# A change to a kernel

A Trainium2 kernel in raw Bass. Each change is traced through the code before it is run; then its result is given, and at the end why.

## The kernel

This version passes the check below. Parts that the changes do not touch are left out, as marked.

~~~python
from contextlib import ExitStack
import concourse.bass as bass
from concourse import mybir
ALU = mybir.AluOpType
ACT = mybir.ActivationFunctionType
AX = mybir.AxisListType
F32 = mybir.dt.float32
F32R = mybir.dt.float32r
BF16 = mybir.dt.bfloat16
I32 = mybir.dt.int32
P = 128
T = 512
# ... lines 13 to 15 left out
BETA_EPS = 1e-6
MASKED = -1e30
def raw(ap):
    return ap.bitcast(F32)
def two_block_kernel(nc, x_in, W_in, conv_w, conv_b, W_g, b_g, forget_base, W_out,
# ... lines 21 to 23 left out
    N, _, D = x_in.shape
    HR = W_out.shape[1]
    C2 = HR // 2
    TAPS = conv_w.shape[2]
# ... lines 28 to 30 left out
    NQ, _, DH = Wq.shape
    K0, K1 = 4, 2
    NB = N * J
    SCALE = float(D) ** -0.5
    assert D == P and I0 == 2 * P and I1 == 2 * P and T == x_in.shape[1]
    root = ExitStack()
    scope = [root]
    def sb(name, shape, dt=F32):
        return scope[-1].enter_context(nc.sbuf_tensor(name, shape, dt))
    def ps(name, shape, dt=F32):
        return scope[-1].enter_context(nc.psum_tensor(name, shape, dt))
    def sem(name):
# ... lines 43 to 48 stand in the diff
        return nc.tensor.matmul(dst, w_lo, m_hi, start=False, stop=stop)
    with root:
        xres = sb("xres", [P, NB, D])
        x_hi = sb("x_hi", [P, N * T], F32R)
        x_lo = sb("x_lo", [P, N * T], F32R)
        yT = sb("yT", [P, N * T])
        gT = sb("gT", [P, N * T], F32R)
        ident = sb("ident", [P, P])
        sel = sb("sel", [P, E0, P], F32R)
        s_const0 = sem("const_zeroed")
# ... lines 59 to 62 left out
        with scope[-1], nc.Block() as block:
            @block.sync
            def _(sp):
                for n in range(N):
                    sp.dma_start(xres[:, n * J:(n + 1) * J, :],
                                 x_in[n].rearrange("(j p) d -> p j d", p=P)).then_inc(s_xload, 16)
                sp.wait_ge(s_xload, 16 * N)
# ... lines 70 to 84 left out
        def norm_and_route(tag, E, K, router_load, router_transposed, bias_load):
            scope.append(ExitStack())
            with scope[-1]:
# ... lines 88 to 90 left out
                xn = sb(tag + "xn", [P, 2, J, D])
# ... lines 92 to 121 left out
                s_hi = sem(tag + "x_hi_ready")
# ... lines 123 to 129 left out
                with nc.Block() as block:
# ... lines 131 to 141 left out
                    def _(dve):
# ... lines 143 to 148 left out
                        nc.vector.tensor_scalar(rstd[:], mv[:, :, 1], LN_EPS, None, ALU.add).then_inc(s_var, 1)
# ... lines 150 to 159 left out
                        nc.vector.tensor_tensor(rw_lo[:, 0:E], rw[:, 0:E], raw(rw_hi[:, 0:E]),
                                                ALU.subtract).then_inc(s_rwh, 1)
# ... lines 162 to 164 left out
                        for n in range(N):
                            if n >= 2:
                                dve.wait_ge(s_tr, n - 1)
                            for j in range(J):
                                k = n * J + j
                                nc.vector.tensor_scalar(xn[:, n % 2, j, :], xres[:, k, :], mv[:, k, 0:1],
                                                        rstd[:, k:k + 1], ALU.subtract,
                                                        ALU.mult).then_inc(s_xn, 1)
                            if n >= 1:
                                dve.wait_ge(s_hi, n)
                                nc.vector.tensor_tensor(x_lo[:, (n - 1) * T:n * T], p_x[:, (n - 1) % 2, :],
                                                        raw(x_hi[:, (n - 1) * T:n * T]),
                                                        ALU.subtract).then_inc(s_lo, 1)
                        dve.wait_ge(s_hi, N)
                        nc.vector.tensor_tensor(x_lo[:, (N - 1) * T:N * T], p_x[:, (N - 1) % 2, :],
                                                raw(x_hi[:, (N - 1) * T:N * T]), ALU.subtract).then_inc(s_lo, 1)
# ... lines 181 to 188 left out
                        if bias_load is not None:
                            dve.wait_ge(s_rb, 16)
                            chain(nc.vector.tensor_tensor(lg[:, :, 0:E], p_lg[:, :, 0:E],
                                                          rb[:, 0:E].unsqueeze(1).broadcast_to([P, NB, E]), ALU.add))
# ... lines 193 to 195 left out
                        chain(nc.vector.tensor_tensor(lg[:, :, 0:E], lg[:, :, 0:E], over_experts(mx[:]), ALU.subtract))
                        dve.wait_ge(s_exp, 1)
                        chain(nc.vector.tensor_reduce(out=sm[:], in_=pr[:, :, 0:E], op=ALU.add, axis=AX.X))
                        chain(nc.vector.reciprocal(sm[:], sm[:]))
                        chain(nc.vector.tensor_tensor(pr[:, :, 0:E], pr[:, :, 0:E], over_experts(sm[:]), ALU.mult))
# ... lines 201 to 212 left out
                        chain(nc.vector.tensor_tensor(pr[:, :, 0:E], pr[:, :, 0:E], cut[:, :, 0:E], ALU.mult))
                        chain(nc.vector.tensor_reduce(out=sm[:], in_=pr[:, :, 0:E], op=ALU.add, axis=AX.X))
                        chain(nc.vector.reciprocal(sm[:], sm[:]))
                        chain(nc.vector.tensor_tensor(pr[:, :, 0:E], pr[:, :, 0:E], over_experts(sm[:]), ALU.mult))
                        chain(nc.vector.memset(c2[:], 0.0))
                        chain(nc.vector.tensor_copy(c_hi[:, :, 0:E], pr[:, :, 0:E]))
                        chain(nc.vector.tensor_copy(c2[:, :, 0:E], raw(c_hi[:, :, 0:E])))
                        nc.vector.tensor_tensor(c2[:, :, 16:16 + E], pr[:, :, 0:E], raw(c_hi[:, :, 0:E]),
                                                ALU.subtract).then_inc(s_c2, 1)
                    @block.scalar
                    def _(act):
                        act.wait_ge(s_var, 1)
                        nc.scalar.activation(rstd[:], rstd[:], ACT.Sqrt).then_inc(s_std, 1)
                        for n in range(N):
                            act.wait_ge(s_tr, n + 1)
                            nc.scalar.activation(x_hi[:, n * T:(n + 1) * T], p_x[:, n % 2, :],
                                                 ACT.Copy).then_inc(s_hi, 1)
                        act.wait_ge(s_rt, 3)
                        nc.scalar.activation(pr[:, :, 0:E], lg[:, :, 0:E], ACT.Exp).then_inc(s_exp, 1)
                        for n in range(N):
                            act.wait_ge(s_gt, n + 1)
                            nc.scalar.activation(gT[:, n * T:(n + 1) * T], p_g[:, n % 2, :],
                                                 ACT.Copy).then_inc(s_gc, 1)
                    @block.tensor
                    def _(pe):
# ... lines 238 to 240 left out
                        for n in range(N):
# ... lines 242 to 249 left out
                        for k in range(NB):
                            if k % J == 0:
                                pe.wait_ge(s_lo, k // J + 1)
                            last = mm3(p_lg[:, k, 0:E], x_hi[:, k * P:(k + 1) * P], x_lo[:, k * P:(k + 1) * P],
# ... lines 254 to 256 left out
                        for n in range(N):
# ... lines 258 to 263 left out
            scope.pop()
        norm_and_route("a_", E0, K0, router_w, False,
                       router_b.rearrange("(a e) -> a e", a=1).broadcast_to([P, E0]))
        scope.append(ExitStack())
        with scope[-1]:
            win_raw = sb("win_raw", [C2, 4, D])
            wg_raw = sb("wg_raw", [C2, 4, HR])
            wout_raw = sb("wout_raw", [D, HR])
            win_hi = sb("win_hi", [D, 4, C2], F32R)
# ... lines 273 to 280 stand in the diff
            fb = sb("fb", [C2, 2])
# ... lines 282 to 301 stand in the diff
            p_i = ps("p_i", [P, 2, T])
            s_ld = sem("r_weights_loaded")
            s_wt = sem("r_weights_transposed")
            s_wh = sem("r_weights_high")
            s_wl = sem("r_weights_low")
            s_small = sem("r_small_step")
            s_sp = sem("r_softplus_step")
            pad = TAPS - 1
            with nc.Block() as block:
                @block.sync
                def _(sp):
# ... lines 313 to 316 left out
                    with nc.allow_non_contiguous_dma(reason="a few hundred bias values"):
                        sp.dma_start(cb[:], conv_b.rearrange("(c p) -> p c", p=C2)).then_inc(s_ld, 16)
                        sp.dma_start(bg[:], b_g.rearrange("(c p) -> p c", p=C2)).then_inc(s_ld, 16)
# ... lines 320 to 322 left out
                def _(pe):
                    pe.wait_ge(s_ld, 7 * 16)
                    for c in range(4):
                        last = nc.tensor.transpose(p_gate[:, 0, c * C2:(c + 1) * C2], win_raw[:, c, :],
                                                   ident[0:C2, 0:C2])
                    last.then_inc(s_wt, 1)
                    for hc in range(2):
                        for gc in range(4):
                            last = nc.tensor.transpose(p_f[0:C2, hc, gc * C2:(gc + 1) * C2],
                                                       wg_raw[:, gc, hc * C2:(hc + 1) * C2], ident[0:C2, 0:C2])
                    last.then_inc(s_wt, 1)
                    for hc in range(2):
                        last = nc.tensor.transpose(p_i[0:C2, 0, hc * P:(hc + 1) * P],
                                                   wout_raw[:, hc * C2:(hc + 1) * C2], ident[:])
                    last.then_inc(s_wt, 1)
                splits = [
                    (lambda: win_hi[:].rearrange("p a b -> p (a b)"), lambda: win_lo[:].rearrange("p a b -> p (a b)"),
                     lambda: p_gate[:, 0, 0:4 * C2], 1),
                    (lambda: wg_hi[:, 0:4, :].rearrange("p a b -> p (a b)"), lambda: wg_lo[:, 0:4, :].rearrange("p a b -> p (a b)"),
# ... lines 342 to 349 stand in the diff
                    for hi, lo, src, need in splits:
                        act.wait_ge(s_wt, need)
                        nc.scalar.activation(hi(), src(), ACT.Copy).then_inc(s_wh, 1)
                    act.wait_ge(s_ld, 7 * 16)
                    nc.scalar.activation(spt[:], fb[:], ACT.Abs).then_inc(s_sp, 1)
                    act.wait_ge(s_sp, 1)
                    nc.scalar.activation(spt[:], spt[:], ACT.Exp, scale=-1.0).then_inc(s_sp, 1)
                    act.wait_ge(s_sp, 2)
                    nc.scalar.activation(spt[:], spt[:], ACT.Ln, bias=1.0).then_inc(s_sp, 1)
                @block.vector
                def _(dve):
                    for k, (hi, lo, src, need) in enumerate(splits):
                        dve.wait_ge(s_wh, k + 1)
# ... lines 363 to 369 stand in the diff
                    dve.wait_ge(s_small, 1)
# ... lines 371 to 377 stand in the diff
            s_xl = sem("r_conv_low")
            s_fi = sem("r_gates_projected")
            s_tf = sem("r_forget_tanh")
            s_ti = sem("r_input_tanh")
            s_al = sem("r_alpha")
            s_a2 = sem("r_alpha_squared")
            s_be = sem("r_beta")
            s_gl = sem("r_gelu")
# ... lines 386 to 489 stand in the diff
            s_l = sem(tag + "weights_low")
            return s_h, s_l
# ... lines 492 to 503 stand in the diff
                p_gate = ps(tag + "p_gate", [P, 2, T])
                p_acc = ps(tag + "p_acc", [P, T])
                p_tr = ps(tag + "p_tr", [P, T])
                B = 1 if gated else 2
                s_up = sem(tag + "up_done")
                s_h = sem(tag + "activated")
                s_lin = sem(tag + "linear_gated")
                s_g = sem(tag + "gated")
                s_hi = sem(tag + "gated_high")
                s_lo = sem(tag + "gated_low")
                s_dn = sem(tag + "down_done")
                s_ys = sem(tag + "tile_sum")
                s_tr = sem(tag + "tile_transposed")
                s_xr = sem(tag + "residual_added")
                s_out = sem(tag + "stored")
                def blocks(run):
                    run(0, first=True, last=False)
                    yield 1, N - 1
                    run(N - 1, first=False, last=True)
# ... lines 523 to 529 stand in the diff
                            pe.wait_ge(s_g, q + 1)
                            nc.tensor.matmul(p_gate[:, e % 2, :], sel[:, e, :], gT[:, tile_cols(n)],
                                             start=True, stop=True)
                            pe.wait_ge(s_h, q + 1)
                            for c in range(2):
                                last = mm3(p_up[:, e % B, c, :], up_hi[:, e, c, :], up_lo[:, e, c, :], x_h, x_l)
                            last.then_inc(s_up, 1)
                            if gated:
                                pe.wait_ge(s_g, q + 2)
                                for c in range(2):
                                    last = mm3(p_lin[:, 0, c, :], lin_hi[:, e, c, :], lin_lo[:, e, c, :], x_h, x_l)
                                last.then_inc(s_lin, 1)
                        def down(n, e):
                            pe.wait_ge(s_lo, n * E + e + 3)
                            if e == 0:
                                pe.wait_ge(s_ys, n + 1)
                                for k, b in enumerate((b2_hi, b2_lo)):
# ... lines 547 to 554 stand in the diff
                            pe.wait_ge(s_xr, n + 1)
                            for j in range(J):
                                last = nc.tensor.transpose(p_tr[:, j * P:(j + 1) * P], ys[:, j * P:(j + 1) * P],
                                                           ident[:])
# ... lines 559 to 574 stand in the diff
                        with pe.Fori(1, N - 1) as n:
                            tile(n, False, False)
                        tile(N - 1, False, True)
                    @block.scalar
                    def _(act):
                        act.sem_inc(s_h, B)
                        def activate(n, e):
                            q = n * E + e
                            act.wait_ge(s_up, q + 1)
                            act.wait_ge(s_g, q + 1)
                            for c in range(2):
                                last = nc.scalar.activation(h[:, e % 2, c, :], p_up[:, e % B, c, :], act_fn,
                                                            bias=bias_up[:, e, c:c + 1])
                            last.then_inc(s_h, 1)
                        def high(n, e):
# ... lines 590 to 596 stand in the diff
                            for k in range(1, E + 1):
                                if k < E:
                                    activate(n, k)
                                elif not last:
                                    activate(n + 1, 0)
                                high(n, k - 1)
                        tile(0, True, False)
                        with act.Fori(1, N - 1) as n:
                            tile(n, False, False)
                        tile(N - 1, False, True)
                    @block.vector
                    def _(dve):
                        dve.sem_inc(s_g, 2)
                        dve.sem_inc(s_lo, 2)
                        dve.sem_inc(s_ys, 1)
                        dve.sem_inc(s_xr, 1)
                        def gate(n, e):
                            q = n * E + e
                            dve.wait_ge(s_h, q + B + 1)
                            dve.wait_ge(s_lo, q + 1)
                            if not gated:
                                nc.vector.tensor_tensor(g[:, e % 2, :, :], h[:, e % 2, :, :],
                                                        p_gate[:, e % 2, :].unsqueeze(1).broadcast_to([P, 2, T]),
                                                        ALU.mult).then_inc(s_g, 1)
                            else:
                                nc.vector.tensor_tensor(h[:, e % 2, :, :], h[:, e % 2, :, :],
                                                        p_gate[:, e % 2, :].unsqueeze(1).broadcast_to([P, 2, T]),
                                                        ALU.mult).then_inc(s_hg, 1)
                                dve.wait_ge(s_hg, q + 1)
                                dve.wait_ge(s_lin, q + 1)
                                for c in range(2):
                                    last = nc.vector.scalar_tensor_tensor(
                                        out=g[:, e % 2, c, :], in0=p_lin[:, 0, c, :], scalar=bias_lin[:, e, c:c + 1],
                                        in1=h[:, e % 2, c, :], op0=ALU.add, op1=ALU.mult)
                                last.then_inc(s_g, 1)
                        def low(n, e):
# ... lines 633 to 642 stand in the diff
                            dve.wait_ge(s_tr, n + 1)
                            rows = xres[:, bass.ds(n * J, J), :]
                            nc.vector.tensor_tensor(rows, p_tr[:].rearrange("p (j d) -> p j d", j=J), rows,
                                                    ALU.add).then_inc(s_xr, 1)
                        def tile(n, first, last):
                            if first:
                                gate(n, 0)
                            for k in range(1, E + 1):
                                if k < E:
                                    gate(n, k)
# ... lines 653 to 659 stand in the diff
                            if last:
                                tile_sum(n)
                                residual(n)
                        s_hg = s_halfgated
                        tile(0, True, False)
                        with dve.Fori(1, N - 1) as n:
                            tile(n, False, False)
                        tile(N - 1, False, True)
                    if store:
                        @block.sync
                        def _(sp):
                            with sp.Fori(0, N) as n:
                                sp.wait_ge(s_xr, n + 2)
                                sp.dma_start(out[bass.ds(n, 1)].rearrange("a (j p) d -> p (a j) d", p=P),
                                             xres[:, bass.ds(n * J, J), :]).then_inc(s_out, 16)
                            sp.wait_ge(s_out, 16 * N)
            scope.pop()
        s_halfgated = sem("half_gated")
        def split_parts(parts, s_hi, s_lo, block, before=0, s_before=None):
            @block.scalar
            def _(act):
                if s_before is not None:
                    act.wait_ge(s_before, before)
                for hi, lo, src in parts:
                    nc.scalar.activation(hi, src, ACT.Copy).then_inc(s_hi, 1)
            @block.vector
            def _(dve):
                for k, (hi, lo, src) in enumerate(parts):
                    dve.wait_ge(s_hi, k + 1)
                    nc.vector.tensor_tensor(lo, src, raw(hi), ALU.subtract).then_inc(s_lo, 1)
        scope.append(ExitStack())
        with scope[-1]:
# ... lines 692 to 696 left out
            b2_hi = sb("b2_hi", [P, D], F32R)
            b2_lo = sb("b2_lo", [P, D], F32R)
            scope.append(ExitStack())
            with scope[-1]:
# ... lines 701 to 703 left out
                b2_raw = sb("b2_raw", [P, D])
# ... lines 705 to 710 left out
                with nc.Block() as block:
# ... lines 712 to 728 left out
                    def _(act):
                        act.wait_ge(s_ew, 5 * 16)
                        for hi, lo, src in parts:
                            nc.scalar.activation(hi, src, ACT.Copy).then_inc(s_ewh, 1)
                    @block.vector
                    def _(dve):
                        nc.vector.memset(b2_raw[:], 0.0).then_inc(s_b2z, 1)
                        for k, (hi, lo, src) in enumerate(parts):
                            dve.wait_ge(s_ewh, k + 1)
                            nc.vector.tensor_tensor(lo, src, raw(hi), ALU.subtract).then_inc(s_ewl, 1)
# ... lines 739 to 741 left out
            experts("e0_", E0, w1_hi, w1_lo, b1T, None, None, None, w2_hi, w2_lo, b2_hi, b2_lo, ACT.Gelu, False)
# ... lines 743 to 745 left out
        with scope[-1]:
            wq_raw = sb("wq_raw", [D, NQ, DH])
            wk_raw = sb("wk_raw", [D, DH])
            wv_raw = sb("wv_raw", [D, DH])
            wp_raw = sb("wp_raw", [NQ * DH, D])
            bp_col = sb("bp_col", [D, 1])
            wq_rep = sb("wq_rep", [D, NQ // 2, 2, 4, DH])
            wk_rep = sb("wk_rep", [D, 8, DH])
            wv_rep = sb("wv_rep", [D, 8, DH])
            wq_hi = sb("wq_hi", [D, NQ // 2, P], F32R)
            wq_lo = sb("wq_lo", [D, NQ // 2, P], F32R)
            wk_hi = sb("wk_hi", [D, P], F32R)
            wk_lo = sb("wk_lo", [D, P], F32R)
            wv_hi = sb("wv_hi", [D, P], F32R)
            wv_lo = sb("wv_lo", [D, P], F32R)
            wp_hi = sb("wp_hi", [D, P], F32R)
            wp_lo = sb("wp_lo", [D, P], F32R)
# ... lines 763 to 806 left out
            with nc.Block() as block:
                @block.sync
                def _(sp):
# ... lines 810 to 813 left out
                    with nc.allow_non_contiguous_dma(reason="128 bias values"):
# ... lines 815 to 838 left out
                def _(dve):
                    dve.wait_ge(s_al_, 5 * 16)
                    nc.vector.tensor_copy(wq_rep[:].rearrange("p a b c d -> p (a b) c d"),
                                          wq_raw[:].unsqueeze(2).broadcast_to([D, NQ, 4, DH])).then_inc(s_rep, 1)
                    nc.vector.tensor_copy(wk_rep[:], wk_raw[:].unsqueeze(1).broadcast_to([D, 8, DH])).then_inc(s_rep, 1)
                    nc.vector.tensor_copy(wv_rep[:], wv_raw[:].unsqueeze(1).broadcast_to([D, 8, DH])).then_inc(s_rep, 1)
# ... lines 845 to 850 left out
                    nc.vector.tensor_scalar(q_m[:], bit[:, 0:1], -1.0, None, ALU.mult).then_inc(s_bits, 1)
                    nc.vector.tensor_scalar(k_m[:], bit[:, 1:2], -1.0, None, ALU.mult).then_inc(s_bits, 1)
                    nc.vector.memset(raw(kz[:]), 0.0)
# ... lines 854 to 859 left out
                    for k, (hi, lo, src) in enumerate(wparts):
                        dve.wait_ge(s_th, k + 1)
                        nc.vector.tensor_tensor(lo, src, raw(hi), ALU.subtract).then_inc(s_tl, 1)
                @block.scalar
                def _(act):
                    act.wait_ge(s_rep, 3)
                    act.wait_ge(s_al_, 5 * 16)
                    for hi, lo, src in wparts:
                        nc.scalar.activation(hi, src, ACT.Copy).then_inc(s_th, 1)
# ... lines 869 to 888 left out
            with nc.Block() as block:
                @block.tensor
                def _(pe):
                    with pe.Fori(0, N) as n:
# ... lines 893 to 897 left out
                        for w_hi_, w_lo_ in [(wk_hi[:], wk_lo[:])] + \
                                [(wq_hi[:, g, :], wq_lo[:, g, :]) for g in range(NQ // 2)] + [(wv_hi[:], wv_lo[:])]:
                            claim()
                            mm3(p_a[:], w_hi_, w_lo_, x_h, x_l).then_inc(s_pa, 1)
# ... lines 902 to 948 left out
                        mm3(p_a[:], wp_hi[:], wp_lo[:], at_hi[:], at_lo[:]).then_inc(s_yo, 1)
                @block.scalar
                def _(act):
                    act.sem_inc(s_ex, 1)
                    with act.Fori(0, N) as n:
                        act.wait_ge(s_pa, n * (NQ // 2 + 3) + 1)
                        nc.scalar.activation(ktmp[:], p_a[:], ACT.Copy).then_inc(s_pah, 1)
                        for g in range(NQ // 2):
                            act.wait_ge(s_pa, n * (NQ // 2 + 3) + 2 + g)
                            nc.scalar.activation(qtmp[:], p_a[:], ACT.Copy).then_inc(s_pah, 1)
                        for hd in range(NQ):
# ... lines 960 to 962 left out
                            nc.scalar.activation(ex[:, hd % 2, :], p_st[:, 0:1280], ACT.Exp,
                                                 scale=SCALE).then_inc(s_ex, 1)
                @block.vector
                def _(dve):
                    dve.sem_inc(s_pad, 1)
                    dve.sem_inc(s_mx, 1)
                    dve.sem_inc(s_at, 1)
                    with dve.Fori(0, N) as n:
                        dve.wait_ge(s_pah, n * (NQ // 2 + 1) + 1)
                        for half in range(2):
                            r = slice(64 * half, 64 * half + 64)
                            last = nc.vector.scalar_tensor_tensor(out=kz[r, half, :], in0=raw(ktmp[r, :]), scalar=k_m[r, :],
                                                                  in1=p_a[r, :], op0=ALU.mult, op1=ALU.add)
                        last.then_inc(s_pad, 1)
                        for g in range(NQ // 2):
                            dve.wait_ge(s_pah, n * (NQ // 2 + 1) + 2 + g)
                            nc.vector.scalar_tensor_tensor(out=qs[:, g, :], in0=raw(qtmp[:]), scalar=q_m[:],
                                                           in1=p_a[:], op0=ALU.mult, op1=ALU.add).then_inc(s_pad, 1)
# ... lines 981 to 1000 left out
                        nc.vector.tensor_copy(mx2[:, :, 0:NQ], raw(mx_hi[:])).then_inc(s_m2, 1)
                        nc.vector.tensor_tensor(mx2[:, :, NQ:2 * NQ], mxs[:], raw(mx_hi[:]), ALU.subtract).then_inc(s_m2, 1)
# ... lines 1003 to 1005 left out
                        dve.sem_inc(s_pad, 1)
                        for half in range(2):
# ... lines 1008 to 1012 left out
                            nc.vector.tensor_tensor(at[num, :], p_o[num, :], rd[num, :], ALU.mult).then_inc(s_at, 1)
# ... lines 1014 to 1016 left out
                        nc.vector.tensor_tensor(at_lo[:], at[:], raw(at_hi[:]), ALU.subtract).then_inc(s_all, 1)
                        dve.wait_ge(s_yo, n + 1)
                        nc.vector.tensor_scalar(yT[:, tile_cols(n)], p_a[:], bp_col[:], None,
                                                ALU.add).then_inc(s_pad, 1)
        scope.pop()
        scope.append(ExitStack())
        with scope[-1]:
# ... lines 1024 to 1030 left out
            b2b_hi = sb("b2b_hi", [P, D], F32R)
            b2b_lo = sb("b2b_lo", [P, D], F32R)
            scope.append(ExitStack())
            with scope[-1]:
# ... lines 1035 to 1040 left out
                b2b_raw = sb("b2b_raw", [P, D])
# ... lines 1042 to 1044 left out
                s_z = sem("m_zeroed")
# ... lines 1046 to 1054 left out
                with nc.Block() as block:
# ... lines 1056 to 1060 left out
                    def _(sp):
# ... lines 1062 to 1067 left out
                        sp.wait_ge(s_z, 2)
# ... lines 1069 to 1116 left out
                    def _(act):
                        for s in range(12):
                            act.wait_ge(s_w, s + 1)
                            nc.scalar.activation(target(s)[0], p_w[:, s % 4, :, :], ACT.Copy).then_inc(s_wh, 1)
                        act.wait_ge(s_l, NLD * 16)
                        nc.scalar.activation(b2b_hi[:], b2b_raw[:], ACT.Copy).then_inc(s_wh, 1)
                    @block.vector
                    def _(dve):
                        nc.vector.memset(br[:], 0.0).then_inc(s_z, 1)
                        nc.vector.memset(b2b_raw[:], 0.0).then_inc(s_z, 1)
# ... lines 1127 to 1131 left out
                        for s in range(12):
                            dve.wait_ge(s_wh, s + 1)
                            hi, lo = target(s)
                            nc.vector.tensor_tensor(lo, p_w[:, s % 4, :, :], raw(hi), ALU.subtract).then_inc(s_wl, 1)
                        dve.wait_ge(s_wh, 13)
                        nc.vector.tensor_tensor(b2b_lo[:], b2b_raw[:], raw(b2b_hi[:]), ALU.subtract).then_inc(s_wl, 1)
# ... lines 1138 to 1162 left out
~~~

## The check

Each version is built for the chip and then run in the instruction-level simulator with its race detector on. The run must end, and the outputs must be finite and agree with the reference within bounds. A version can fail by a data race, a semaphore race, a deadlock, NaN or inf, wrong values, a read of memory that it has not written, or a refusal by the build. The simulator fills memory that was never written with NaN and refuses most reads of bytes that still belong to an earlier tile. The race detector takes semaphore waits and drains, with what follows from them, as order. Queue order serves between TensorE's matmuls and transposes, except in the row-tile case below; on another engine it does not order a compute instruction's write after an earlier compute instruction's read, whatever the distance. It also counts as data races, when nothing orders them, two engines on one PSUM bank and 32-partition quadrant, reads included; two matmuls from different row tiles of one tiling mode into one bank and quadrant; and two Pool instructions in which different Q7 cores both read or both write the same 16 partitions, the cores being counted from each operand's start partition. A wait on an engine's compute instruction covers its earlier compute instructions. Most reads of SBUF or PSUM bytes last written under another tensor's name are refused, padding included.

## Change 1, to the kernel above

~~~diff
--- before.py
+++ after.py
@@ -43,6 +43,10 @@
         return root.enter_context(nc.semaphore(name))
     def tile_cols(n):
         return bass.ds(n * T, T)
+    def wait_apart(eng, semaphore, value):
+        eng.wait_ge(semaphore, 1)
+        eng.wait_ge(semaphore, value)
+        eng.wait_ge(semaphore, 1)
     def mm3(dst, w_hi, w_lo, m_hi, m_lo, start=True, stop=True):
         nc.tensor.matmul(dst, w_hi, m_hi, start=start, stop=False)
         nc.tensor.matmul(dst, w_hi, m_lo, start=False, stop=False)
@@ -273,8 +277,7 @@
             win_lo = sb("win_lo", [D, 4, C2], F32R)
             wg_hi = sb("wg_hi", [C2, 8, C2], F32R)
             wg_lo = sb("wg_lo", [C2, 8, C2], F32R)
-            wo_hi = sb("wo_hi", [C2, 2, D], F32R)
-            wo_lo = sb("wo_lo", [C2, 2, D], F32R)
+            wo = sb("wo", [C2, 2, D])
             cw = sb("cw", [C2, 2, TAPS])
             cb = sb("cb", [C2, 2])
             bg = sb("bg", [C2, 4])
@@ -282,20 +285,20 @@
             kf = sb("kf", [C2, 2])
             spt = sb("spt", [C2, 2])
             one_eps = sb("one_eps", [C2, 1])
-            xp = sb("xp", [C2, 2, 4 + T])
-            xb = sb("xb", [C2, 2, 2, T])
+            xp = sb("xp", [C2, 4, 4 + T])
+            cv = sb("cv", [C2, 2, T])
+            xb = sb("xb", [C2, 4, T])
             xb_hi = sb("xb_hi", [C2, 2, T], F32R)
             xb_lo = sb("xb_lo", [C2, 2, T], F32R)
             tf = sb("tf", [C2, 2, T])
-            ti = sb("ti", [C2, 2, T])
-            al = sb("al", [C2, 2, T])
+            ti = sb("ti", [C2, 4, T])
+            al = sb("al", [C2, 4, T])
+            sq = sb("sq", [C2, 2, T])
             be = sb("be", [C2, 2, T])
-            gl = sb("gl", [C2, 2, T])
+            gl = sb("gl", [C2, 4, T])
             xs = sb("xs", [C2, 2, T])
             hs = sb("hs", [C2, 2, T])
             z = sb("z", [C2, 2, T])
-            z_hi = sb("z_hi", [C2, 2, T], F32R)
-            z_lo = sb("z_lo", [C2, 2, T], F32R)
             p_gate = ps("p_gate", [P, 2, T])
             p_xb = ps("p_xb", [P, 2, T])
             p_f = ps("p_f", [P, 2, T])
@@ -342,8 +345,6 @@
                      lambda: p_f[0:C2, 0, 0:4 * C2], 2),
                     (lambda: wg_hi[:, 4:8, :].rearrange("p a b -> p (a b)"), lambda: wg_lo[:, 4:8, :].rearrange("p a b -> p (a b)"),
                      lambda: p_f[0:C2, 1, 0:4 * C2], 2),
-                    (lambda: wo_hi[:].rearrange("p a b -> p (a b)"), lambda: wo_lo[:].rearrange("p a b -> p (a b)"),
-                     lambda: p_i[0:C2, 0, 0:2 * P], 3),
                 ]
                 @block.scalar
                 def _(act):
@@ -363,7 +364,9 @@
                         nc.vector.tensor_tensor(lo(), src(), raw(hi()), ALU.subtract).then_inc(s_wl, 1)
                     dve.wait_ge(s_ld, 7 * 16)
                     nc.vector.memset(xp[:], 0.0)
-                    nc.vector.memset(one_eps[:], 1.0 + BETA_EPS)
+                    nc.vector.memset(one_eps[:], (1.0 + BETA_EPS) / 4)
+                    dve.wait_ge(s_wt, 3)
+                    nc.vector.tensor_copy(wo[:].rearrange("p a b -> p (a b)"), p_i[0:C2, 0, 0:2 * P])
                     nc.vector.tensor_scalar(bg[:], bg[:], 0.5, None, ALU.mult)
                     nc.vector.tensor_scalar(kf[:], fb[:], 0.0, None, ALU.max).then_inc(s_small, 1)
                     dve.wait_ge(s_sp, 3)
@@ -371,7 +374,8 @@
                     nc.vector.tensor_tensor(kf[:], kf[:], spt[:], ALU.add).then_inc(s_small, 1)
                     dve.wait_ge(s_small, 2)
                     nc.vector.tensor_scalar(kf[:], kf[:], -ALPHA_SCALE / 2, None, ALU.mult).then_inc(s_small, 1)
-            s_proj = sem("r_projected")
+            s_a = sem("r_input_projected")
+            s_g = sem("r_gate_projected")
             s_xp = sem("r_conv_input")
             s_xb = sem("r_conv_step")
             s_xh = sem("r_conv_high")
@@ -386,104 +390,159 @@
             s_u = sem("r_scan_input_step")
             s_h = sem("r_scanned")
             s_z = sem("r_gated")
-            s_zh = sem("r_gated_high")
-            s_zl = sem("r_gated_low")
             s_y = sem("r_output")
             s_yc = sem("r_output_stored")
+            def both(buf, n):
+                return buf[:, bass.ds((n % 2) * 2, 2), :]
+            def chunk(buf, n, c):
+                return buf[:, bass.ds((n % 2) * 2 + c, 1), :]
             with nc.Block() as block:
                 @block.tensor
                 def _(pe):
-                    def project(n):
+                    def project_input(n):
                         for c in range(2):
                             last = mm3(p_xb[0:C2, c, :], win_hi[:, 2 + c, :], win_lo[:, 2 + c, :],
                                        x_hi[:, tile_cols(n)], x_lo[:, tile_cols(n)])
-                        last.then_inc(s_proj, 1)
+                        last.then_inc(s_a, 1)
                     def project_gate(n):
                         for c in range(2):
                             last = mm3(p_gate[0:C2, c, :], win_hi[:, c, :], win_lo[:, c, :],
                                        x_hi[:, tile_cols(n)], x_lo[:, tile_cols(n)])
-                        last.then_inc(s_proj, 1)
-                    with pe.Fori(0, N) as n:
-                        pe.wait_ge(s_yc, n + 1)
-                        project(n)
-                        project_gate(n)
+                        last.then_inc(s_g, 1)
+                    def gates(n):
                         pe.wait_ge(s_xl, n + 1)
+                        pe.wait_ge(s_ti, 2 * n + 1)
                         for gc in range(4):
                             dst = (p_f if gc < 2 else p_i)[0:C2, gc % 2, :]
                             for hc in range(2):
                                 last = mm3(dst, wg_hi[:, 4 * hc + gc, :], wg_lo[:, 4 * hc + gc, :],
                                            xb_hi[:, hc, :], xb_lo[:, hc, :], start=hc == 0, stop=hc == 1)
                         last.then_inc(s_fi, 1)
-                        pe.wait_ge(s_zl, n + 1)
+                    def output(n):
+                        pe.wait_ge(s_z, n + 1)
                         for hc in range(2):
-                            last = mm3(p_xb[:, 0, :], wo_hi[:, hc, :], wo_lo[:, hc, :], z_hi[:, hc, :], z_lo[:, hc, :],
-                                       start=hc == 0, stop=hc == 1)
+                            last = nc.tensor.matmul(p_xb[:, 0, :], wo[:, hc, :], z[:, hc, :],
+                                                    start=hc == 0, stop=hc == 1)
                         last.then_inc(s_y, 1)
+                    def turn(n, before=True, after=2):
+                        gates(n)
+                        if before:
+                            pe.wait_ge(s_xp, n + min(after, 1) + 1)
+                            output(n - 1)
+                        if after == 2:
+                            pe.wait_ge(s_xp, n + 2)
+                            pe.wait_ge(s_yc, n + 1)
+                            project_input(n + 2)
+                        if after >= 1:
+                            pe.wait_ge(s_gl, n + 1)
+                            project_gate(n + 1)
+                    pe.sem_inc(s_y, 1)
+                    project_input(0)
+                    project_gate(0)
+                    pe.wait_ge(s_xp, 1)
+                    project_input(1)
+                    turn(0, before=False)
+                    with pe.Fori(1, N - 2) as n:
+                        turn(n)
+                    turn(N - 2, after=1)
+                    turn(N - 1, after=0)
+                    pe.wait_ge(s_yc, N)
+                    output(N - 1)
                 @block.scalar
                 def _(act):
                     act.sem_inc(s_yc, 1)
-                    with act.Fori(0, N) as n:
-                        act.wait_ge(s_proj, 2 * n + 1)
-                        nc.scalar.activation(xp[:, :, pad:pad + T], p_xb[0:C2, :, :], ACT.Copy).then_inc(s_xp, 1)
-                        act.wait_ge(s_proj, 2 * n + 2)
-                        nc.scalar.activation(gl[:], p_gate[0:C2, :, :], ACT.Gelu).then_inc(s_gl, 1)
+                    act.sem_inc(s_ti, 1)
+                    def conv_input(n):
+                        wait_apart(act, s_a, n + 1)
+                        nc.scalar.activation(xp[:, bass.ds((n % 2) * 2, 2), pad:pad + T], p_xb[0:C2, :, :],
+                                             ACT.Copy).then_inc(s_xp, 1)
+                    def gelu(n):
+                        wait_apart(act, s_g, n + 1)
+                        nc.scalar.activation(both(gl, n), p_gate[0:C2, :, :], ACT.Gelu).then_inc(s_gl, 1)
+                    def gates(n):
                         act.wait_ge(s_fi, n + 1)
                         for c in range(2):
                             nc.scalar.activation(tf[:, c, :], p_f[0:C2, c, :], ACT.Tanh, bias=bg[:, c:c + 1],
                                                  scale=0.5).then_inc(s_tf, 1)
                         for c in range(2):
-                            nc.scalar.activation(ti[:, c, :], p_i[0:C2, c, :], ACT.Tanh, bias=bg[:, 2 + c:3 + c],
-                                                 scale=0.5).then_inc(s_ti, 1)
+                            nc.scalar.activation(chunk(ti, n, c), p_i[0:C2, c:c + 1, :], ACT.Tanh,
+                                                 bias=bg[:, 2 + c:3 + c], scale=0.5).then_inc(s_ti, 1)
                         for c in range(2):
-                            act.wait_ge(s_tf, 2 * n + c + 1)
-                            nc.scalar.activation(al[:, c, :], tf[:, c, :], ACT.Exp, bias=kf[:, c:c + 1],
+                            wait_apart(act, s_tf, 2 * n + c + 1)
+                            nc.scalar.activation(chunk(al, n, c), tf[:, c:c + 1, :], ACT.Exp, bias=kf[:, c:c + 1],
                                                  scale=kf[:, c:c + 1]).then_inc(s_al, 1)
-                        act.wait_ge(s_al, 2 * n + 2)
-                        nc.scalar.activation(be[:], al[:], ACT.Square).then_inc(s_a2, 1)
+                        wait_apart(act, s_al, 2 * n + 2)
+                        nc.scalar.activation(sq[:], both(al, n), ACT.Square).then_inc(s_a2, 1)
+                        act.wait_ge(s_u, 2 * n + 1)
                         act.wait_ge(s_a2, n + 1)
-                        nc.scalar.activation(be[:], be[:], ACT.Sqrt, bias=one_eps[:, 0:1],
-                                             scale=-1.0).then_inc(s_be, 1)
-                        act.wait_ge(s_y, n + 1)
+                        nc.scalar.activation(be[:], sq[:], ACT.Sqrt, bias=one_eps[:, 0:1],
+                                             scale=-0.25).then_inc(s_be, 1)
+                    def store(n):
+                        wait_apart(act, s_y, n + 2)
                         nc.scalar.activation(yT[:, tile_cols(n)], p_xb[:, 0, :], ACT.Copy).then_inc(s_yc, 1)
+                    def turn(n, before=True, after=2):
+                        gates(n)
+                        if before:
+                            store(n - 1)
+                        if after == 2:
+                            conv_input(n + 2)
+                        if after >= 1:
+                            gelu(n + 1)
+                    conv_input(0)
+                    gelu(0)
+                    conv_input(1)
+                    turn(0, before=False)
+                    with act.Fori(1, N - 2) as n:
+                        turn(n)
+                    turn(N - 2, after=1)
+                    turn(N - 1, after=0)
+                    store(N - 1)
                 @block.vector
                 def _(dve):
-                    with dve.Fori(0, N) as n:
+                    def convolve(n):
                         dve.wait_ge(s_xp, n + 1)
                         for k in range(TAPS):
                             for c in range(2):
-                                tap = xp[:, c, pad - k:pad - k + T]
+                                tap = xp[:, bass.ds((n % 2) * 2 + c, 1), pad - k:pad - k + T]
                                 w = cw[:, c, TAPS - 1 - k:TAPS - k]
+                                steps = [cv[:, c:c + 1, :], chunk(xb, n, c)]
                                 if k == 0:
-                                    nc.vector.tensor_scalar(xb[:, 0, c, :], tap, w, cb[:, c:c + 1], ALU.mult,
+                                    nc.vector.tensor_scalar(steps[0], tap, w, cb[:, c:c + 1], ALU.mult,
                                                             ALU.add).then_inc(s_xb, 1)
                                 else:
-                                    dve.wait_ge(s_xb, 2 * TAPS * n + 2 * (k - 1) + c + 1)
-                                    nc.vector.scalar_tensor_tensor(out=xb[:, k % 2, c, :], in0=tap, scalar=w,
-                                                                   in1=xb[:, (k - 1) % 2, c, :], op0=ALU.mult,
+                                    dve.wait_ge(s_xb, n * (2 * TAPS) + 2 * (k - 1) + c + 1)
+                                    nc.vector.scalar_tensor_tensor(out=steps[k % 2], in0=tap, scalar=w,
+                                                                   in1=steps[1 - k % 2], op0=ALU.mult,
                                                                    op1=ALU.add).then_inc(s_xb, 1)
-                        conv = xb[:, (TAPS - 1) % 2, :, :]
-                        dve.wait_ge(s_xb, 2 * TAPS * n + 2 * TAPS)
-                        nc.vector.tensor_copy(xb_hi[:], conv).then_inc(s_xh, 1)
+                        dve.wait_ge(s_xb, n * (2 * TAPS) + 2 * TAPS)
+                    def split(n):
+                        nc.vector.tensor_scalar(xb_hi[:], both(xb, n), 1.0, None, ALU.mult).then_inc(s_xh, 1)
                         dve.wait_ge(s_xh, n + 1)
-                        nc.vector.tensor_tensor(xb_lo[:], conv, raw(xb_hi[:]), ALU.subtract).then_inc(s_xl, 1)
-                        dve.wait_ge(s_ti, 2 * n + 2)
-                        nc.vector.scalar_tensor_tensor(out=xs[:], in0=ti[:], scalar=1.0, in1=conv, op0=ALU.add,
-                                                       op1=ALU.mult).then_inc(s_u, 1)
-                        dve.wait_ge(s_u, 2 * n + 1)
+                        nc.vector.tensor_tensor(xb_lo[:], both(xb, n), raw(xb_hi[:]), ALU.subtract).then_inc(s_xl, 1)
+                    def scan(n):
+                        dve.wait_ge(s_ti, 2 * n + 3)
+                        nc.vector.scalar_tensor_tensor(out=xs[:], in0=both(ti, n), scalar=1.0, in1=both(xb, n),
+                                                       op0=ALU.add, op1=ALU.mult).then_inc(s_u, 1)
+                        dve.wait_ge(s_u, 2 * n + 2)
                         dve.wait_ge(s_be, n + 1)
-                        nc.vector.scalar_tensor_tensor(out=xs[:], in0=xs[:], scalar=0.5, in1=be[:], op0=ALU.mult,
-                                                       op1=ALU.mult).then_inc(s_u, 1)
-                        dve.wait_ge(s_u, 2 * n + 2)
+                        nc.vector.tensor_tensor(xs[:], xs[:], be[:], ALU.mult).then_inc(s_u, 1)
+                        dve.wait_ge(s_u, 2 * n + 3)
                         for c in range(2):
-                            nc.vector.tensor_tensor_scan(hs[:, c, :], al[:, c, :], xs[:, c, :], 0.0, ALU.mult,
-                                                         ALU.add).then_inc(s_h, 1)
+                            nc.vector.tensor_tensor_scan(hs[:, c, :], al[:, bass.ds((n % 2) * 2 + c, 1), :].rearrange(
+                                "p a t -> p (a t)"), xs[:, c, :], 0.0, ALU.mult, ALU.add).then_inc(s_h, 1)
                         dve.wait_ge(s_h, 2 * n + 2)
                         dve.wait_ge(s_gl, n + 1)
-                        nc.vector.tensor_tensor(z[:], gl[:], hs[:], ALU.mult).then_inc(s_z, 1)
-                        dve.wait_ge(s_z, n + 1)
-                        nc.vector.tensor_copy(z_hi[:], z[:]).then_inc(s_zh, 1)
-                        dve.wait_ge(s_zh, n + 1)
-                        nc.vector.tensor_tensor(z_lo[:], z[:], raw(z_hi[:]), ALU.subtract).then_inc(s_zl, 1)
+                        dve.wait_ge(s_y, n + 1)
+                        nc.vector.tensor_tensor(z[:], both(gl, n), hs[:], ALU.mult).then_inc(s_z, 1)
+                    dve.sem_inc(s_u, 1)
+                    convolve(0)
+                    split(0)
+                    with dve.Fori(0, N - 1) as n:
+                        convolve(n + 1)
+                        dve.wait_ge(s_fi, n + 1)
+                        split(n + 1)
+                        scan(n)
+                    scan(N - 1)
         scope.pop()
         def split_weights(tag, parts):
             s_h = sem(tag + "weights_high")
@@ -492,12 +551,14 @@
         def experts(tag, E, up_hi, up_lo, bias_up, lin_hi, lin_lo, bias_lin, dn_hi, dn_lo, b2_hi, b2_lo, act_fn,
                     store):
             gated = lin_hi is not None
+            LAG = 3
+            BUFS = 4
             scope.append(ExitStack())
             with scope[-1]:
                 h = sb(tag + "h", [P, 2, 2, T])
                 g = sb(tag + "g", [P, 2, 2, T])
-                g_hi = sb(tag + "g_hi", [P, 2, 2, T], F32R)
-                g_lo = sb(tag + "g_lo", [P, 2, 2, T], F32R)
+                g_hi = sb(tag + "g_hi", [P, BUFS, 2, T], F32R)
+                g_lo = sb(tag + "g_lo", [P, BUFS, 2, T], F32R)
                 ys = sb(tag + "ys", [P, T])
                 p_up = ps(tag + "p_up", [P, 2, 2, T]) if not gated else ps(tag + "p_up", [P, 1, 2, T])
                 p_lin = ps(tag + "p_lin", [P, 1, 2, T]) if gated else None
@@ -523,7 +584,7 @@
                 with nc.Block() as block:
                     @block.tensor
                     def _(pe):
-                        pe.sem_inc(s_dn, 2)
+                        pe.sem_inc(s_dn, BUFS)
                         def up(n, e):
                             q = n * E + e
                             x_h, x_l = x_hi[:, tile_cols(n)], x_lo[:, tile_cols(n)]
@@ -547,8 +608,8 @@
                                     nc.tensor.matmul(p_acc[:], b[:], gT[:, tile_cols(n)],
                                                      start=k == 0, stop=False)
                             for c in range(2):
-                                last = mm3(p_acc[:], dn_hi[:, e, c, :], dn_lo[:, e, c, :], g_hi[:, e % 2, c, :],
-                                           g_lo[:, e % 2, c, :], start=False, stop=(e == E - 1 and c == 1))
+                                last = mm3(p_acc[:], dn_hi[:, e, c, :], dn_lo[:, e, c, :], g_hi[:, e % BUFS, c, :],
+                                           g_lo[:, e % BUFS, c, :], start=False, stop=(e == E - 1 and c == 1))
                             last.then_inc(s_dn, 1)
                         def turn_back(n):
                             pe.wait_ge(s_ys, n + 2)
@@ -559,16 +620,16 @@
                             last.then_inc(s_tr, 1)
                         def tile(n, first, last):
                             if first:
-                                up(n, 0)
-                                up(n, 1)
-                            for k in range(2, E + 2):
+                                for e in range(LAG):
+                                    up(n, e)
+                            for k in range(LAG, E + LAG):
                                 if k < E:
                                     up(n, k)
                                 elif not last:
                                     up(n + 1, k - E)
-                                if k == 5 and not first:
+                                if k == 6 and not first:
                                     turn_back(n - 1)
-                                down(n, k - 2)
+                                down(n, k - LAG)
                             if last:
                                 turn_back(n)
                         tile(0, True, False)
@@ -590,7 +651,7 @@
                             q = n * E + e
                             act.wait_ge(s_g, q + 3)
                             act.wait_ge(s_dn, q + 1)
-                            nc.scalar.activation(g_hi[:, e % 2, :, :], g[:, e % 2, :, :], ACT.Copy).then_inc(s_hi, 1)
+                            nc.scalar.activation(g_hi[:, e % BUFS, :, :], g[:, e % 2, :, :], ACT.Copy).then_inc(s_hi, 1)
                         def tile(n, first, last):
                             if first:
                                 activate(n, 0)
@@ -633,10 +694,11 @@
                             q = n * E + e
                             dve.wait_ge(s_hi, q + 1)
                             dve.wait_ge(s_dn, q + 1)
-                            nc.vector.tensor_tensor(g_lo[:, e % 2, :, :], g[:, e % 2, :, :], raw(g_hi[:, e % 2, :, :]),
+                            nc.vector.tensor_tensor(g_lo[:, e % BUFS, :, :], g[:, e % 2, :, :],
+                                                    raw(g_hi[:, e % BUFS, :, :]),
                                                     ALU.subtract).then_inc(s_lo, 1)
                         def tile_sum(n):
-                            dve.wait_ge(s_dn, n * E + E + 2)
+                            dve.wait_ge(s_dn, n * E + E + BUFS)
                             dve.wait_ge(s_xr, n + 1)
                             nc.vector.tensor_tensor(ys[:], p_acc[:], yT[:, tile_cols(n)], ALU.add).then_inc(s_ys, 1)
                         def residual(n):
@@ -653,7 +715,7 @@
                                 elif not last:
                                     gate(n + 1, 0)
                                 low(n, k - 1)
-                                if not first and k == 1:
+                                if not first and k == 2:
                                     tile_sum(n - 1)
                                 if not first and k == 6:
                                     residual(n - 1)
~~~

### Trace

1. Hunks in order.
- `wait_apart`: three waits on one semaphore, values 1, value, 1.
- `wo_hi`/`wo_lo` become `wo` [C2,2,D] F32.
- `xp`, `xb`, `ti`, `al`, `gl` become four-deep (two tile slots of two chunks). `cv` and `sq` are new; `z_hi`/`z_lo` go.
- The third `splits` entry goes. DVE copies `p_i` into `wo` after `s_wt` 3; `one_eps` is quartered.
- `s_proj` splits into `s_a` and `s_g`; `s_zh`/`s_zl` go; `both`/`chunk` are new.
- PE, ACT and DVE streams are software-pipelined over `p_xb`, `p_gate`, `p_f`, `p_i`.
- Experts: `LAG = 3`, `BUFS = 4`; `g_hi`/`g_lo` four slots; `turn_back` at k 6, `tile_sum` at k 2.

2. Is `wo` written under its own name before the matmul reads it? `dve.wait_ge(s_wt, 3)` precedes the copy of `p_i[0:C2, 0, 0:2 * P]`, which is 256 fp32 filled by two transposes. The matmul is in the next Block. `wo` and `z` are both F32, and `p_xb[:, 0, :]` is 512 fp32, one bank. Legal.

3. Arithmetic: `be` = sqrt((1+eps)/4 − a²/4), half the old value, and the 0.5 in `xs` is dropped. The product is unchanged.

4. PE `gates(n)` overwrites `p_f`/`p_i`. It waits `s_ti` 2n+1; with the initial 1, tanh of tiles 0..n−1 is done, `tf` being earlier on ACT. n=0 needs 1, n=1 needs 3. The line closes it.

5. DVE buffers. With TAPS even, the last tap lands in `steps[1]`, the `xb` slot (TAPS is not printed, but the old code used `(TAPS - 1) % 2`). `cv` is rewritten only after the `s_xb` wait closing the previous `convolve`. `split(n+1)` rewrites `xb_hi`/`xb_lo` after `s_fi` n+1, so PE `gates(n)` has read them. `convolve(n+1)` overwrites the `xb` slot of tile n−1, whose last reader precedes instructions waited for through `s_u`. `z` waits `s_y` n+1, meaning output(n−1) has finished.

6. ACT buffers.
- `al`/`ti` slot n%2 was last read by scan(n−2). `s_fi` n+1 implies `s_xl` n+1, and split(n) follows scan(n−2) with its `s_h` wait in between.
- `be(n)` waits `s_u` 2n+1, covering tile n−1's multiply.
- `gelu(n+1)` reuses the slot z(n−1) read. `store(n-1)` waits `s_y` n+1, hence output(n−1), hence `s_z` n.
- `conv_input(n+2)` reuses the slot convolve(n) read, covered through `s_fi` n+1.

7. `p_xb` bank 0 carries three uses: project_input, output, and the ACT reads by `conv_input` and `store`.
- Opening: project_input(0), then `s_xp` 1, then project_input(1). In turn 0, `s_xp` 2 and `s_yc` 1 (the initial increment) precede project_input(2). Sound.
- Middle turn n: output(n−1) waits `s_xp` n+2, so `conv_input(n+1)` is done. On ACT that sits in turn n−1, after `store(n-2)`, so that read is covered too. Then `s_yc` n+1 covers store(n−1) before project_input(n+2). Sound.

8. Does the tail keep that cover? Number the last turns.
- ACT turn N−3: gates(N−3), store(N−4), conv_input(N−1), gelu(N−2). `s_xp` reaches N here, its final value.
- ACT turn N−2 (`after=1`): gates(N−2), store(N−3), gelu(N−1).
- PE turn N−2: output(N−3) after `s_xp` N, which covers store(N−4). With `after=1` the block holding `pe.wait_ge(s_yc, n + 1)` is skipped. project_gate(N−1) waits `s_gl` N−1, gelu(N−2), still in ACT turn N−3.
- PE turn N−1 (`after=0`): gates(N−1), then `s_xp` n+0+1 = N, then output(N−2), writing `p_xb[:, 0, :]`.
The question is what orders store(N−3)'s read of `p_xb[:, 0, :]` before that write.

9. The waits that output(N−2) inherits:
- `s_xp` N: conv_input(N−1), before store(N−3) on ACT.
- `s_ti` 2N−1: tanh of N−2, inside ACT gates(N−2), before store(N−3).
- `s_xl` N: split(N−1), on DVE after `s_xp` N and `s_fi` N−1.
- `s_z` N−1: z(N−2), which waited `s_ti` 2N−1, `s_be` N−1 (sqrt of N−2, last of ACT gates(N−2)), `s_gl` N−1 (turn N−3) and `s_y` N−1, that is output(N−3), a PE event.
Every ACT event reached lies before store(N−3). After store(N−3), ACT raises only `s_yc` N−1 and `s_gl` N before its next gates. PE reads neither until `pe.wait_ge(s_yc, N)`, which stands after turn N−1, and DVE takes `s_gl` N only in scan(N−1). ACT gates(N−1) waits on PE, not the reverse.

10. So ACT's read by store(N−3) and PE's write by output(N−2) have no path between them. Both use bank 0 of `p_xb`, all four quadrants. In likely timing the store ends first, since DVE still has a multiply, two scans and another multiply to do. Elapsed time is not an order for the detector, however. The Trainium skill's PSUM page says the hardware neither arbitrates nor stalls between two engines in one bank and quadrant, so order must come from semaphores. The case arises for any N the loop split allows, as the last two turns are peeled.

11. Final output(N−1): `s_yc` N covers store(N−2). Sound.

12. Experts. `high(q)` waits `s_dn` q+1 with initial 4, so down(q−4) freed the slot; `low` likewise. up(q+3) before down(q) needs at most activate(q+2) and gate(q+2). Those need low(q) and down(q−4), with no cycle. `tile_sum` at k 2 follows gate(n,2); down(n−1,E−1) needs only up(n,2) before it. `turn_back` at k 6 follows up(n,6), which DVE's gate(n,6) needs before `residual`. `e % BUFS` needs E divisible by 4 to match q; E is not printed.

13. SBUF grows about 15 KiB in the recurrent scope and 16 KiB in the experts scope; N and E are not printed, so no total can be formed.

14. Weighing: the build and the main loops appear sound, and the waits form no cycle. The one found fault is the unordered pair at the tail, store(N−3) against output(N−2) on `p_xb` bank 0. It is independent of schedule to a detector that goes by semaphore order, so a data race is forecast.

Verdict before the run: it fails with a data race (chance of passing: 9 in 100).

### Result

The version failed with a data race.

~~~text
PsumBankConflict: PSUM bank conflict (core 0): PE WRITE(p_xb) and the earlier Activation READ(p_xb) both use PSUM bank 2, partitions 0-31, and nothing orders them: the earlier instruction is Activation instruction #101 and engine PE is only synchronized with Activation instructions through #100.
Prior Instruction I-1063 : ACT Activation wait:S[r_output]>=1 out=[dt.float32@yT_set+2560:[[4096, 128], [1, 512]]] in=[dt.float32@p_xb_set:[[1024, 128], [1, 512]], 0, 1, 0] func=ActivationFunctionType.Copy  update:S[r_output_stored]++1
Current Instruction I-887 :  PE Matmult wait:S[r_gated]>=7 out=[dt.float32@p_xb_set:[[1024, 128], [1, 512]]] in=[dt.float32@z_set:[[1024, 96], [1, 512]], dt.float32@wo_set:[[256, 96], [1, 128]]] start_tensor_calc=True stop_tensor_calc=False tile_size=(128, 128) tile_position=(0, 0) 
~~~

## Trying a fix

Steps 9 and 10 found it: Activation #101 is `store(N-3)`, with PE ordered only through #100, and the matmul waiting for `r_gated` 7 is `output(N-2)`, so N is 8. Before that output, PE must wait for `s_yc` N-1.

~~~diff
--- before.py
+++ after.py
@@ -429,4 +429,6 @@
                         if before:
                             pe.wait_ge(s_xp, n + min(after, 1) + 1)
+                            if after == 0:
+                                pe.wait_ge(s_yc, n)
                             output(n - 1)
                         if after == 2:
~~~

In the last turn n is N-1; with the initial increment, `s_yc` reaches N-1 when `store(N-3)` finishes, so its read precedes the write. That store needs only `output(N-3)`, already issued, so no deadlock arises. The next increment, from `store(N-2)`, follows the guarded output through `s_y`. No memory is added. The remaining risk is a fault in the deeper experts pipeline, which the first stop may have hidden. Chance of passing: 88 in 100.

The patched version passed the check.

The pass bears out the cause; no chip ran the patched version. The patch cures the fault: `output(N-2)` now waits for a store that it must follow, and the pipelining stays. The order added is only that needed one. The forecast's "needs only `output(N-3)`" is too narrow: on ACT that store also stands behind `gates(N-2)`, with its waits on `s_fi` and `s_u`. Both are met without the guarded output, so no deadlock follows.

## Why change 1 failed

The deciding rule, that accesses by two engines to one PSUM bank and quadrant must be ordered, comes from the message; the Trainium skill's PSUM page has it too: an error and wrong data on overlap. Before the change, `pe.wait_ge(s_yc, n + 1)` opened every tile, ahead of any write to `p_xb`. In the changed version a chip is exposed if the store lags; no run on a chip shows whether it would.

The trace in hindsight. The forecast was right. Steps 8 to 10 decided it, and step 9's inherited waits recount correctly.

One false step: 1, "The third `splits` entry goes". The list printed has four entries; the fourth, with need 3, was removed.

Step 5's even TAPS, step 12's divisibility of E by 4 and step 13's missing total rested on values not printed. The patched version keeps all those lines and passes, which settles them for the check. Step 10's "likely timing" fits the message, which calls the ACT read the earlier one in the simulator; no run shows it for a chip.

To carry over. When a software-pipelined loop is peeled, list for each tail turn the waits its flags skip, and check whether a skipped wait also ordered a later write after another engine's read of the same bytes. In PSUM check this for any accesses by two engines to one bank and quadrant, reads included.
